# A change to a kernel

A Trainium2 kernel in raw Bass. Each change is traced through the code before it is run; then its result is given, and at the end why.

## The inputs

From the reference program:

~~~python
kernel_name = 'mk_flamingo_gated_d1_seqx_r4_667d55'
~~~

The reference program's inputs, by name, type and shape:

~~~text
x: float32 [8, 112, 256]
ctx_1024: float32 [8, 375, 256]
g_xattn: float32 [1]
g_ffn: float32 [1]
L0_xattn_Wq: float32 [256, 256]
L0_xattn_bq: float32 [256]
L0_xattn_Wk: float32 [256, 256]
L0_xattn_bk: float32 [256]
L0_xattn_Wv: float32 [256, 256]
L0_xattn_bv: float32 [256]
L0_xattn_Wo: float32 [256, 256]
L0_xattn_bo: float32 [256]
L0_ffn_gate_w: float32 [256, 8]
L0_ffn_gate_b: float32 [8]
L0_ffn_sw1: float32 [1, 256, 512]
L0_ffn_sb1: float32 [1, 512]
L0_ffn_sw2: float32 [1, 256, 256]
L0_ffn_sb2: float32 [1, 256]
L0_ffn_rw1: float32 [8, 256, 512]
L0_ffn_rb1: float32 [8, 512]
L0_ffn_rw2: float32 [8, 256, 256]
L0_ffn_rb2: float32 [8, 256]
~~~

## The kernel

This version passes the check below. Parts that the changes do not touch are left out, as marked.

~~~python
from contextlib import ExitStack
import concourse.bass as bass
from concourse import mybir
BF16 = mybir.dt.bfloat16
I32 = mybir.dt.int32
U32 = mybir.dt.uint32
F32 = mybir.dt.float32
F32R = mybir.dt.float32r
ALU = mybir.AluOpType
ACT = mybir.ActivationFunctionType
AX = mybir.AxisListType
B, S, D = 8, 112, 256
HEADS, HD = 16, 16
KC = D // 128
TOK = B * S
HALF = TOK // 2
G = 4
NG = HEADS // G
E = 9
ER = 8
F = 256
PIECES = 3
PW = 512
EPS = 1e-5
NEG = -1e30
LEAST = -3e38
PART = 128
TOP = 2
NT = TOP * TOK // PART + ER - 1
POOL_SUMS = (0, 3, 6)
XG = 4
NV = 4
def block_kernel(nc, x, ctxT, wqT, wkT, wvT, woT, bqk, bvo, gates, gate_w, gate_b, w_all, b_routed,
                 b1_shared, b2_shared, out):
    with ExitStack() as ctx:
        def sb(name, shape, dt=F32, scope=ctx):
            return scope.enter_context(nc.sbuf_tensor(name, shape, dt))
        def sem(name):
            return ctx.enter_context(nc.semaphore(name))
        x_sb = sb("x_sb", [S, B, D])
        w_hi = sb("w_hi", [128, E * PIECES * PW], F32R)
        w_lo = sb("w_lo", [128, E * PIECES * PW], F32R)
        ident = sb("ident", [128, 128])
        gate_cols = sb("gate_cols", [128, 2])
        tanh_gate = sb("tanh_gate", [128, 2])
        stats = sb("stats", [S, B, 6])
        meanvar = sb("meanvar", [S, B, 2])
        std = sb("std", [S, B])
# ... lines 49 to 65 left out
        sums = sb("sums", [S, HEADS], scope=att)
# ... lines 67 to 93 left out
        first = sb("first", [S, B])
        hot = sb("hot", [S, TOP, B, ER])
        both = sb("both", [S, 2 * B, ER], BF16)
        rank = sb("rank", [S, B, ER])
        before = sb("before", [S, S], BF16)
        ones_b = sb("ones_b", [S, 128], BF16)
        iota_j = sb("iota_j", [128, ER, 7])
# ... lines 101 to 143 left out
        gg = sb("gg", [128, 2, F])
        x_flat = x_sb[:, :, :].rearrange("p b d -> p (b d)")
        acc = x2n
        route = ctx.enter_context(ExitStack())
# ... lines 148 to 163 left out
        x_rows = nc.dram_tensor("x_rows", [TOK, D], F32, kind="Internal").ap()
        y_rows = nc.dram_tensor("y_rows", [TOP * TOK + NT * PART, D], F32, kind="Internal").ap()
        bank = [ctx.enter_context(nc.psum_tensor(f"bank{n}", [128, 512], F32)) for n in range(8)]
        def grid(t, p, n, w):
            return t[0:p, 0:n * w].rearrange("p (n w) -> p n w", n=n)
# ... lines 169 to 189 left out
        s_st2 = sem("meanvars_ready")
        s_st, s_stats, s_std, s_rstd, s_xh = (
            sem("stats_ready"), sem("meanvar_ready"), sem("std_ready"), sem("rstd_ready"), sem("xhat_ready"))
        s_xt, s_xts = sem("xhat_transposed"), sem("xhatT_ready")
# ... lines 194 to 200 left out
            sem("probs_ready"), sem("sums_ready"))
        s_pt, s_pts, s_pv = sem("probs_transposed"), sem("pT_ready"), sem("pv_done")
        s_rs, s_re, s_rt, s_rts = (
            sem("rsum_ready"), sem("rexp_ready"), sem("rsum_transposed"), sem("rT_ready"))
# ... lines 205 to 234 left out
        def head_rows(h):
            return slice(HD * (h % 8), HD * (h % 8) + HD)
        @block.sync
        def _(sp):
            def load_x(n):
                half = slice(n * B // 2, (n + 1) * B // 2)
                sp.dma_start(x_sb[:, half, :], x[:, half, :]).then_inc(s_x[n], 16)
            def load_ctx(n):
                half = slice(n * HALF, (n + 1) * HALF)
                sp.dma_start(ctxT_sb[:, :, half], ctxT[:, :, half]).then_inc(s_ctx[n], 16)
# ... lines 245 to 255 left out
            def load_keys(p, h):
                g = h // G
                sp.dma_start(k_diag[head_rows(h), g::2, h % G, bass.ds(p % 2 * 2, 2), :],
                             kT[head_rows(h), :, bass.ds(p * (2 * S), 2 * S)]).then_inc(s_kd[g], 16)
            def load_weights(e, j):
                sp.wait_ge(s_wlo, PIECES * (e - 1) + j + 1)
                sp.dma_start(raw[:, j, :], w_all[bass.ds(PIECES * e + j, 1)].rearrange("a p n -> (a p) n"))\
                    .then_inc(s_raw[j], 16)
            def load_ahead(p, first=False, more=True):
                for b in range(2):
                    for g in range(NG):
                        if g:
                            load_weights(2 * p + 1 + b, g - 1)
                        if more and b == 0:
                            for h in (2 * g, 2 * g + 1):
                                if h % G == 0:
                                    if not first:
                                        sp.wait_ge(s_sc, NG * (2 * p - 1) + h // G + 3)
                                    sp.wait_ge(s_kd[h // G], 16 * G * (p + 1))
                                load_keys(p + 1, h)
# ... lines 276 to 311 left out
        def _(pool):
# ... lines 313 to 321 left out
            def split(e, j):
                    at = bass.ds(PW * (PIECES * e + j), PW)
                    pool.wait_ge(s_whi, PIECES * e + j + 1)
                    nc.gpsimd.tensor_tensor(w_lo[:, at], raw[:, j, :], w_hi[:, at], ALU.subtract)\
                        .then_inc(s_wlo, 1)
            def shift(b, g):
                pool.wait_ge(s_mk, NG * b + g + 1)
                nc.gpsimd.tensor_tensor(sc_sb[:, g % 2, :, :], sc_sb[:, g % 2, :, :],
                                        rowmax[:, g % 2, :].unsqueeze(2).to_broadcast([S, G, S]), ALU.subtract)\
                    .then_inc(s_sh, 1)
# ... lines 332 to 353 left out
            nc.gpsimd.memset(both[:, 0:B, :], 0.0)
            nc.gpsimd.memset(before[:, :], 1.0)
            nc.gpsimd.memset(less[:, :, :], 1.0).then_inc(s_fc, 1)
            pool.wait_ge(s_fc, 3)
            nc.gpsimd.affine_select(out=before[:, :], in_=before[:, :], compare_op=ALU.is_gt, fill=0.0,
                                    base=0, pattern=[[1, S]], channel_multiplier=-1)
            nc.gpsimd.affine_select(out=less[:, :, :], in_=less[:, :, :], compare_op=ALU.is_gt, fill=0.0,
# ... lines 361 to 377 left out
            def gather(t):
                if t >= XG:
                    pool.wait_ge(s_xtp, t - XG + 1)
                nc.gpsimd.indirect_dma_start(
                    xg[:, t % XG, :], None, x_rows, bass.IndirectOffsetOnAxis(ap=tok_i[:, t:t + 1], axis=0),
                    bounds_check=TOK - 1).then_inc(s_xg[t % XG], 16)
            def scatter(t):
                pool.wait_ge(s_yo, t + 1)
                nc.gpsimd.indirect_dma_start(
                    y_rows, bass.IndirectOffsetOnAxis(ap=row_i[:, t:t + 1], axis=0), ye[:, t % 2, :], None,
                    bounds_check=TOP * TOK + NT * PART - 1).then_inc(s_yw[t % 2], 16)
            pool.wait_ge(s_idx, 1)
# ... lines 390 to 397 left out
            for n, b in enumerate(POOL_SUMS):
# ... lines 399 to 401 left out
                pool.wait_ge(s_psum, n + 1)
                nc.gpsimd.tensor_tensor(acc[:, b, :], acc[:, b, :], x_sb[:, b, :], ALU.add).then_inc(s_fin[b], 1)
        @block.tensor
        def _(pe):
            def keep_clock(n, ps=bank[7]):
                for _ in range(n):
                    nc.tensor.matmul(ps[:, 0:256], ident[:, :], ident[:, :].unsqueeze(1).to_broadcast([128, 2, 128]),
                                     start=True, stop=True)
            def project(ps, w, rhs, m, n):
                for k in range(KC):
                    last = nc.tensor.matmul(ps[:, 0:HALF], w[:, k, m * 128:(m + 1) * 128],
                                            rhs[:, k, n * HALF:(n + 1) * HALF], start=(k == 0), stop=(k == KC - 1))
                return last
            def keys(n):
                pe.wait_ge(s_ctx[n], 16)
                if n:
                    pe.wait_ge(s_xts, KC)
                for m in range(KC):
                    project(bank[2 * n + m], wk_sb, ctxT_sb, m, n).then_inc(s_k, 1)
            def turn_xhat(n):
                for b in range(4 * n, 4 * n + 4):
                    pe.wait_ge(s_xh, b + 1)
                    for k in range(KC):
                        mm = nc.tensor.transpose(bank[2 * n + 2 + k][:, (b % 4) * S:(b % 4 + 1) * S],
                                                 xhat[:, b, k * 128:(k + 1) * 128], ident[0:S, 0:S])
                mm.then_inc(s_xt, 1)
            def queries(n):
                pe.wait_ge(s_xts, KC * (n + 1))
                for m in range(KC):
                    if n:
                        pe.wait_ge(s_kt, KC + m + 1)
                    project(bank[4 - 2 * n + m], wq_sb, xhatT, m, 0).then_inc(s_q, 1)
            def values(p):
                if p >= 2:
                    pe.wait_ge(s_vs, p - 1)
                for b in (2 * p, 2 * p + 1):
                    for k in range(KC):
                        mm = nc.tensor.matmul(bank[6 + p % 2][0:S, (b % 2) * D:(b % 2 + 1) * D],
                                              ctxT_sb[:, k, b * S:(b + 1) * S], wv_sb[:, k, :],
                                              start=(k == 0), stop=(k == KC - 1))
                mm.then_inc(s_v, 1)
# ... lines 443 to 452 left out
            def scores(b, g, first):
                if g % 2 == 0:
                    pe.wait_ge(s_qn[g // 2], b + 1)
                pe.wait_ge(s_kd[g % 2], 16 * G * (b // 2 + 1))
                if not (first and g < 2):
                    pe.wait_ge(s_mk, NG * b + g - 1)
                nc.tensor.matmul(sc_ps[g % 2], q_now[:, g // 2, :],
                                 k_diag[:, g, :, bass.ds(b % 4, 1), :].rearrange("p h o s -> p h (o s)"),
                                 start=True, stop=True).then_inc(s_sc, 1)
            def turn(b, g, first):
                pe.wait_ge(s_ex, NG * b + g + 1)
                if not (first and g < 2):
                    pe.wait_ge(s_pts, NG * b + g - 1)
                for h in range(G):
                    mm = nc.tensor.transpose(pT_ps[g % 2][:, h, :], probs[:, g, h, :], ident[0:S, 0:S])
                mm.then_inc(s_pt, 1)
# ... lines 469 to 481 left out
            def turn_rsum(b, first):
                pe.wait_ge(s_re, b + 1)
                if not first:
                    pe.wait_ge(s_rts, b)
                for k in range(KC):
                    mm = nc.tensor.transpose(rT_ps[:, k, :],
                                             rexp[:, 8 * k:8 * k + 8, :].rearrange("p a d -> p (a d)"),
                                             ident[0:S, 0:S])
                mm.then_inc(s_rt, 1)
            def out_proj(b, first):
                pe.wait_ge(s_on, b + 1)
                if first:
                    pe.wait_ge(s_wo, 16)
                    pe.wait_ge(s_vs, B // 2)
                else:
                    pe.wait_ge(s_yb, b)
                for k in range(KC):
                    mm = nc.tensor.matmul(y_ps, oT_sb[:, k, :], wo_sb[:, k, :], start=(k == 0), stop=(k == KC - 1))
                mm.then_inc(s_y, 1)
            def attend(i, now=True, more=True, last=True, second=False, third=False):
                for g in range(NG):
                    if now and g:
                        scores(i, g, False)
                    if not now and g == 1:
                        keep_clock(4)
                    if last and g == 1:
                        out_proj(i - 2, third)
                    turn(i - 1, g, second)
                    if g:
                        pv(i - 1, g - 1, second)
                turn_rsum(i - 1, second)
                if more:
                    scores(i + 1, 0, False)
                pv(i - 1, NG - 1, second)
            pe.wait_ge(s_kt, KC)
            scores(0, 0, True)
# ... lines 518 to 527 left out
            scores(1, 0, False)
            attend(1, last=False, second=True)
            attend(2, third=True)
            with pe.Fori(3, B - 1) as i:
# ... lines 532 to 556 left out
            SHARED = (E - 1) * PIECES * PW
            def shared_up(n, between=None):
                pe.wait_ge(s_x2lo, 2 * (n + 1))
                for m in range(KC):
                    for half in range(2):
                        if between and m and half:
                            between()
                        if n == 0:
# ... lines 565 to 567 left out
                        for k in range(KC):
                            at = SHARED + k * PW + half * F + m * 128
                            terms = ((w_hi, x2T_hi), (w_hi, x2T_lo), (w_lo, x2T_hi))
                            for i, (w, xt) in enumerate(terms):
                                mm = nc.tensor.matmul(bank[2 * m + half][:, 0:HALF], w[:, at:at + 128],
                                                      xt[:, k, n * HALF:(n + 1) * HALF],
                                                      start=(k == 0 and i == 0), stop=(k == KC - 1 and i == 2))
                        mm.then_inc(s_us, 1)
            def count_pairs():
                pe.wait_ge(s_fc, 4)
                pe.wait_ge(s_hot, 1)
                for b in range(B):
                    mm = nc.tensor.matmul(cnt_ps, ones_b[:, :], both[:, B + b, :], start=(b == 0), stop=(b == B - 1))
                mm.then_inc(s_cnt, 1)
                nc.tensor.matmul(pos_ps, before[:, :], both[:, B:, :], start=True, stop=False)
                for back in range(1, B):
                    mm = nc.tensor.matmul(pos_ps, ones_b[:, 0:S], both[:, B - back:2 * B - back, :],
                                          start=False, stop=(back == B - 1))
                mm.then_inc(s_pos, 1)
# ... lines 587 to 589 left out
            def shared_down(n):
                pe.wait_ge(s_gsl, 2 * (n + 1))
                for p in (2 * n, 2 * n + 1):
                    if p == 3:
                        pe.wait_ge(s_idx, 1)
                    for b in (2 * p, 2 * p + 1):
                        ps = bank[4 + p][0:S, (b % 2) * D:(b % 2 + 1) * D]
                        t = slice(b * S, (b + 1) * S)
                        for k in range(KC):
                            at = SHARED + KC * PW + k * D
                            terms = ((gs_hi, w_hi), (gs_hi, w_lo), (gs_lo, w_hi))
                            for i, (g, w) in enumerate(terms):
                                mm = nc.tensor.matmul(ps, g[:, k, t], w[:, at:at + D],
                                                      start=(k == 0 and i == 0), stop=(k == KC - 1 and i == 2))
                    mm.then_inc(s_ys, 1)
            pe.wait_ge(s_slot, 1)
# ... lines 606 to 612 left out
            def split_product(ps, par, sel, parts_hi, parts_lo, col, width, bias_at):
                nc.tensor.matmul(ps, sel[:, par, :].to_broadcast([128, 128]), bias[:, bias_at:bias_at + width],
                                 start=True, stop=False)
                for k in range(KC):
                    rh = w_hi[:, bass.ds(col + k * width, width)]
                    rl = w_lo[:, bass.ds(col + k * width, width)]
                    nc.tensor.matmul(ps, parts_hi[:, par, k, :], rh, start=False, stop=False)
                    nc.tensor.matmul(ps, parts_hi[:, par, k, :], rl, start=False, stop=False)
                    mm = nc.tensor.matmul(ps, parts_lo[:, par, k, :], rh, start=False, stop=(k == KC - 1))
                return mm
            def turn_x(t, n, first):
                par = n % 2
                pe.wait_ge(s_xg[n], (t // XG + 1) * 16)
                if not first:
                    pe.wait_ge(s_xtl, t - 1)
                for k in range(KC):
                    mm = nc.tensor.transpose(xt_ps[par][:, k, :], xg[:, n, k * 128:(k + 1) * 128], ident[:, :])
                mm.then_inc(s_xtp, 1)
            def up(t, par, col, first):
                pe.wait_ge(s_xtl, t + 1)
                if not first:
                    pe.wait_ge(s_gg, t - 1)
                split_product(h_ps[par][:, :], par, sel_up, xT_hi, xT_lo, col, 2 * F, 0).then_inc(s_h, 1)
            def turn_g(t, par, first):
                pe.wait_ge(s_gg, t + 1)
                if not first:
                    pe.wait_ge(s_gtl, t - 1)
                for k in range(2):
                    mm = nc.tensor.transpose(gt_ps[par][:, k, :], gg[:, par, k * 128:(k + 1) * 128], ident[:, :])
                mm.then_inc(s_gt, 1)
            def down(t, par, col, first):
                pe.wait_ge(s_gtl, t + 1)
                if not first:
                    pe.wait_ge(s_yo, t - 1)
                split_product(ye_ps[par][:, 0:D], par, sel_down, gT_hi, gT_lo, col + 2 * PW, D, 2 * F).then_inc(s_ye, 1)
            def column(t):
                return pe.value_load(tile_col[0:1, bass.ds(t, 1)], min_val=0, max_val=(ER - 1) * PIECES * PW)
            def tile_step(t, n, at, first=False, second=False, third=False, more=True):
                par = n % 2
                if more:
                    turn_x(t + 1, (n + 1) % XG, first)
                up(t, par, at[n] if n in at else column(t), first or second)
                if more and n + 1 < XG:
                    at[n + 1] = column(t + 1)
                if second:
                    pe.wait_ge(s_yse, B // 2)
                if not first:
                    turn_g(t - 1, 1 - par, second or third)
                if not (first or second):
                    down(t - 2, par, at[n - 2] if n - 2 in at else column(t - 2), third)
            keep_clock(3, bank[1])
# ... lines 664 to 668 left out
            tile_step(0, 0, at, first=True)
            tile_step(1, 1, at, second=True)
            tile_step(2, 2, at, third=True)
            tile_step(3, 3, at)
# ... lines 673 to 682 left out
        def _(act):
# ... lines 684 to 686 left out
            def root(lo, hi, nth):
                act.wait_ge(s_stats, nth)
                nc.scalar.activation(std[:, lo:hi], std[:, lo:hi], ACT.Sqrt).then_inc(s_std, 1)
            root(0, B // 2, 1)
            act.wait_ge(s_bqk, 16)
            def take_keys(n):
                for m in range(KC):
                    act.wait_ge(s_k, 2 * n + m + 1)
                    nc.scalar.activation(kT[:, m, n * HALF:(n + 1) * HALF], bank[2 * n + m][:, 0:HALF], ACT.Identity,
                                         bias=bqk_sb[:, 1, m:m + 1]).then_inc(s_kt, 1)
            def take_xhatT(n):
                act.wait_ge(s_xt, n + 1)
                if n:
                    act.wait_ge(s_q, KC)
                for k in range(KC):
                    nc.scalar.activation(xhatT[:, k, :], bank[2 * n + 2 + k][:, 0:HALF],
                                         ACT.Copy).then_inc(s_xts, 1)
            def take_queries(b, k, first=False):
                if not first:
                    act.wait_ge(s_sc, NG * (b - 1) + 2 * k + 2)
                nc.scalar.activation(q_now[:, k, :], qT[:, k, bass.ds(b * S, S)], ACT.Copy).then_inc(s_qn[k], 1)
            def take_qT(n):
                for m in range(KC):
                    if n == 0 and m:
                        act.wait_ge(s_qt, 1)
                        take_queries(0, 0, first=True)
                    act.wait_ge(s_q, 2 * n + m + 1)
                    nc.scalar.activation(qT[:, m, n * HALF:(n + 1) * HALF], bank[4 - 2 * n + m][:, 0:HALF],
                                         ACT.Identity, bias=bqk_sb[:, 0, m:m + 1]).then_inc(s_qt, 1)
            def take_values(b):
                for par in range(2):
                    ins = nc.scalar.activation(
                        v_pad[:, :, par, par, :],
                        v_sb[:, bass.ds(b, 1), :].rearrange("p o (a q d) -> p (o a) q d", q=2, d=HD)[:, :, par, :],
                        ACT.Copy)
                ins.then_inc(s_vp, 1)
            def exps(b, g, first):
                act.wait_ge(s_sh, NG * b + g + 1)
                if not first:
                    act.wait_ge(s_pt, NG * (b - 1) + g + 1)
                    act.wait_ge(s_sum, NG * (b - 1) + g + 1)
                nc.scalar.activation(probs[:, g, :, :], sc_sb[:, g % 2, :, :], ACT.Exp, scale=HD ** -0.5)\
                    .then_inc(s_ex, 1)
            def take_pT(b, g, first):
                act.wait_ge(s_pt, NG * b + g + 1)
                if not (first and g < 2):
                    act.wait_ge(s_pv, NG * b + g - 1)
                nc.scalar.activation(pT_sb[:, g % 2, :, :], pT_ps[g % 2], ACT.Copy).then_inc(s_pts, 1)
            def round_weights(e, j):
                act.wait_ge(s_raw[j], 16 * (e + 1))
                nc.scalar.activation(w_hi[:, bass.ds(PW * (PIECES * e + j), PW)], raw[:, j, :], ACT.Copy)\
                    .then_inc(s_whi, 1)
            def take_rT(b, first):
                act.wait_ge(s_rt, b + 1)
                if not first:
                    act.wait_ge(s_on, b)
                nc.scalar.activation(rT_sb[:, :, :], rT_ps, ACT.Copy).then_inc(s_rts, 1)
            def attend(i, now=True, before=True, more=True, first=False, second=False):
                for g in range(NG):
                    if before:
                        take_pT(i - 1, g, second)
                    if g == NG - 1 and before:
                        take_rT(i - 1, second)
                    if g == 0 and before:
                        exps(i - 1, NG - 1, second)
                    if g and now:
                        exps(i, g - 1, first)
                    if g >= 2 and more:
                        take_queries(i + 1, g - 2)
                    if g < PIECES:
                        round_weights(i, g)
                if before:
                    act.wait_ge(s_pv, NG * i)
                if now:
                    take_values(i)
            take_keys(0)
            root(B // 2, B, 2)
            take_xhatT(0)
            act.wait_ge(s_gates, 16)
            nc.scalar.activation(tanh_gate[:, :], gate_cols[:, :], ACT.Tanh).then_inc(s_tg, 1)
            take_qT(0)
            act.wait_ge(s_qt, KC)
            take_queries(0, 1, first=True)
            take_keys(1)
            take_xhatT(1)
            exps(0, 0, True)
            round_weights(0, 0)
            exps(0, 1, True)
            round_weights(0, 1)
            take_queries(1, 0)
            take_qT(1)
            exps(0, 2, True)
            round_weights(0, 2)
            take_queries(1, 1)
            act.wait_ge(s_vs, B // 2)
            act.wait_ge(s_const, 5)
            act.wait_ge(s_qt, 2 * KC)
            take_values(0)
            attend(1, second=True)
            with act.Fori(2, B - 1) as i:
                attend(i)
            attend(B - 1, more=False)
            attend(B, now=False, more=False)
            nc.scalar.preload_act_table(ACT.Sqrt)
            root(0, B, 3)
            nc.scalar.preload_act_table(ACT.Exp)
            for n in range(2):
                act.wait_ge(s_x2t, n + 1)
                for k in range(KC):
                    src, at = bank[2 * n + k][:, 0:HALF], slice(n * HALF, (n + 1) * HALF)
                    nc.scalar.activation(x2T[:, k, at], src, ACT.Copy).then_inc(s_x2t32, 1)
            act.wait_ge(s_gl, 32)
            for n in range(2):
                for k in range(KC):
                    src, at = bank[2 * n + k][:, 0:HALF], slice(n * HALF, (n + 1) * HALF)
                    nc.scalar.activation(x2T_hi[:, k, at], src, ACT.Copy).then_inc(s_x2hi, 1)
                act.wait_ge(s_lgt, n + 1)
                nc.scalar.activation(lgT[:, n * HALF:(n + 1) * HALF], bank[4 + n][0:ER, 0:HALF], ACT.Identity,
                                     bias=gb_sb[:, :]).then_inc(s_lgts, 1)
            act.wait_ge(s_b, 48)
            nc.scalar.activation(b1s_half[:, :], b1s[:, 0:KC], ACT.Copy, scale=0.5).then_inc(s_tha, 1)
            act.wait_ge(s_gexp, 1)
            nc.scalar.activation(pg[:, :, :], pg[:, :, :], ACT.Exp).then_inc(s_gexp, 1)
            act.wait_ge(s_tha, 1)
            def shared_parts(t):
                m, a, b, u = t % 2, a_sh[t % 2], b_sh[t % 2], u_sh[t % 2]
                act.wait_ge(s_us, 2 * t + 1)
                if t == 1:
                    act.wait_ge(s_xr, 32)
                if t >= 2:
                    act.wait_ge(s_gs, t - 1)
                nc.scalar.activation(b, bank[2 * m][:, 0:HALF], ACT.Tanh, bias=b1s_half[:, m:m + 1],
                                     scale=0.5).then_inc(s_tha, 1)
                nc.scalar.activation(a, bank[2 * m][:, 0:HALF], ACT.Identity, bias=b1s_half[:, m:m + 1],
                                     scale=0.5)
                act.wait_ge(s_tha, t + 2)
                nc.scalar.activation(u, b, ACT.Copy, bias=1.0).then_inc(s_aa, 1)
                act.wait_ge(s_us, 2 * t + 2)
                act.wait_ge(s_aa, t + 1)
                nc.scalar.activation(b, bank[2 * m + 1][:, 0:HALF], ACT.Identity,
                                     bias=b1s[:, KC + m:KC + m + 1]).then_inc(s_bb, 1)
            def shared_high(t):
                m, at = t % 2, slice(t // 2 * HALF, (t // 2 + 1) * HALF)
                act.wait_ge(s_gs, t + 1)
                nc.scalar.activation(gs_hi[:, m, at], g_sh[:, m, at], ACT.Copy).then_inc(s_gsh, 1)
            shared_parts(0)
            for t in range(1, 4):
                shared_parts(t)
                shared_high(t - 1)
            shared_high(3)
            def take_x(t, par, first):
                act.wait_ge(s_xtp, t + 1)
                if not first:
                    act.wait_ge(s_h, t - 1)
                nc.scalar.activation(xT_hi[:, par, :, :], xt_ps[par], ACT.Copy).then_inc(s_xth, 1)
            def tanh_a(t, par, first):
                act.wait_ge(s_h, t + 1)
                if not first:
                    act.wait_ge(s_ug, t - 1)
                nc.scalar.activation(th[:, par, :], h_ps[par][:, 0:F], ACT.Tanh, scale=0.5).then_inc(s_th, 1)
            def take_g(t, par, first):
                act.wait_ge(s_gt, t + 1)
                if not first:
                    act.wait_ge(s_ye, t - 1)
                nc.scalar.activation(gT_hi[:, par, :, :], gt_ps[par], ACT.Copy).then_inc(s_gth, 1)
            def weigh(t, par, first):
                act.wait_ge(s_ye, t + 1)
                if not first:
                    act.wait_ge(s_yw[par], (t // 2) * 16)
                nc.scalar.activation(ye[:, par, :], ye_ps[par][:, 0:D], ACT.Copy, scale=slot_w[:, bass.ds(t, 1)])\
                    .then_inc(s_yo, 1)
            def tile_step(t, par, first=False, second=False, third=False, fourth=False, more=True, now=True):
                if now:
                    if more:
                        take_x(t + 1, 1 - par, first)
                    tanh_a(t, par, first or second)
                if not first:
                    take_g(t - 1, 1 - par, second or third)
                if not (first or second):
                    weigh(t - 2, par, third or fourth)
            act.wait_ge(s_idx, 1)
            act.wait_ge(s_sw, 1)
            act.wait_ge(s_bias, 32)
            take_x(0, 0, True)
            tile_step(0, 0, first=True)
            tile_step(1, 1, second=True)
            tile_step(2, 0, third=True)
            tile_step(3, 1, fourth=True)
            with act.Fori(4, NT - 1, 2) as t:
                tile_step(t, 0)
                tile_step(t + 1, 1)
            tile_step(NT - 1, 0, more=False)
            tile_step(NT, 1, now=False)
            weigh(NT - 1, 0, False)
        @block.vector
        def _(dve):
            def norm(src, dst, lo, hi, nth, before):
                for b in range(lo, hi):
                    dve.wait_ge(s_st, before + b - lo + 1)
                    nc.vector.bn_aggr(meanvar[:, b, :], stats[:, b, :]).then_inc(s_st2, 1)
                dve.wait_ge(s_st2, before + hi - lo)
                nc.vector.tensor_scalar(std[:, lo:hi], meanvar[:, lo:hi, 1], EPS, None, ALU.add).then_inc(s_stats, 1)
                dve.wait_ge(s_std, nth)
                nc.vector.reciprocal(rstd[:, lo:hi], std[:, lo:hi]).then_inc(s_rstd, 1)
                dve.wait_ge(s_rstd, nth)
                for b in range(lo, hi):
                    nc.vector.tensor_scalar(dst[:, b, :], src[:, b, :], meanvar[:, b, 0:1], rstd[:, b:b + 1],
                                            ALU.subtract, ALU.mult).then_inc(s_xh, 1)
            for n in range(2):
                lo, hi = n * B // 2, (n + 1) * B // 2
                dve.wait_ge(s_x[n], 16)
                for b in range(lo, hi):
                    nc.vector.bn_stats(stats[:, b, :], x_sb[:, b, :]).then_inc(s_st, 1)
                norm(x_sb, xhat, lo, hi, n + 1, lo)
            dve.wait_ge(s_bvo, 16)
            dve.wait_ge(s_xt, 1)
            def add_bv(p):
                dve.wait_ge(s_v, p + 1)
                nc.vector.tensor_tensor(v_sb[:, 2 * p:2 * p + 2, :], grid(bank[6 + p % 2], S, 2, D),
                                        bvo_sb[:, 0:1, :].to_broadcast([S, 2, D]), ALU.add).then_inc(s_vs, 1)
            def mask_scores(g):
                for h in range(G):
                    ins = nc.vector.tensor_tensor_reduce(
                        out=sc_sb[:, g % 2, h, :], in0=sc_ps[g % 2][:, h, :], in1=mask[:, :], scale=1.0,
                        scalar=LEAST, op0=ALU.add, op1=ALU.max, accum_out=rowmax[:, g % 2, h:h + 1])
                ins.then_inc(s_mk, 1)
            def sum_probs(b, g):
                dve.wait_ge(s_ex, NG * b + g + 1)
                nc.vector.tensor_reduce(sums[:, G * g:G * g + G], probs[:, g, :, :], AX.X, ALU.add)\
                    .then_inc(s_sum, 1)
            def recip_sums(b, first):
                dve.wait_ge(s_sum, NG * (b + 1))
                nc.vector.reciprocal(rsum[:, :], sums[:, :]).then_inc(s_rs, 1)
                dve.wait_ge(s_rs, b + 1)
                if not first:
                    dve.wait_ge(s_rt, b)
                nc.vector.tensor_copy(rexp[:, :, :], rsum[:, :].unsqueeze(2).to_broadcast([S, HEADS, HD]))\
                    .then_inc(s_re, 1)
            def norm_outputs(b, first):
                dve.wait_ge(s_rts, b + 1)
                dve.wait_ge(s_pv, NG * (b + 1))
                if not first:
                    dve.wait_ge(s_y, b)
                nc.vector.tensor_tensor(oT_sb[:, :, :], oT_ps, rT_sb[:, :, :], ALU.mult).then_inc(s_on, 1)
            def residual(b):
                at = bass.ds(b, 1)
                dve.wait_ge(s_y, b + 1)
                nc.vector.tensor_tensor(y_sb[:, :], y_ps, bvo_sb[:, 1, :], ALU.add).then_inc(s_yb, 1)
                dve.wait_ge(s_yb, b + 1)
                xb = x_sb[:, at, :].rearrange("p o d -> p (o d)")
                nc.vector.scalar_tensor_tensor(out=xb, in0=y_sb[:, :], scalar=tanh_gate[0:S, 0:1], in1=xb,
                                               op0=ALU.mult, op1=ALU.add).then_inc(s_x2, 1)
                dve.wait_ge(s_x2, b + 1)
                nc.vector.bn_stats(stats[:, at, :].rearrange("p o d -> p (o d)"), xb).then_inc(s_st, 1)
            def attend(i, now=True, before=True, last=True, first=False, second=False):
                for g in range(NG):
                    if now:
                        dve.wait_ge(s_sc, NG * i + g + 1)
                    if now and g >= 2:
                        sum_probs(i, g - 2)
                    elif before and g < 2:
                        sum_probs(i - 1, g + 2)
                    if now:
                        mask_scores(g)
                    if g == 1 and before:
                        recip_sums(i - 1, second)
                    if g == 2 and last:
                        residual(i - 2)
                if before:
                    norm_outputs(i - 1, second)
            dve.wait_ge(s_tg, 1)
            dve.wait_ge(s_const, 4)
            add_bv(0)
            add_bv(1)
            for g in range(NG):
                dve.wait_ge(s_sc, g + 1)
                if g >= 2:
                    sum_probs(0, g - 2)
                mask_scores(g)
            add_bv(2)
            add_bv(3)
            attend(1, last=False, second=True)
            with dve.Fori(2, B) as i:
                attend(i)
            attend(B, now=False)
            residual(B - 1)
            norm(x_sb, x2n, 0, B, 3, B)
            dve.wait_ge(s_b, 48)
            nc.vector.tensor_copy(b_hi[:, :], b_raw[:, :]).then_inc(s_brow, 1)
            dve.wait_ge(s_brow, 1)
            nc.vector.tensor_tensor(b_lo[:, :], b_raw[:, :], b_hi[:, :], ALU.subtract).then_inc(s_brow, 1)
            steps = [0]
            def step(ins):
                steps[0] += 1
                ins.then_inc(s_chain, 1)
                dve.wait_ge(s_chain, steps[0])
            def over_e(t):
                return t.unsqueeze(2).to_broadcast([S, B, ER])
            dve.wait_ge(s_fc, 4)
            step(nc.vector.tensor_scalar(late[:, 0:1], row8[:, :], ER - 0.5, -float(ER), ALU.is_ge, ALU.mult))
            step(nc.vector.tensor_tensor(row8[:, :], row8[:, :], late[:, 0:1], ALU.add))
            dve.wait_ge(s_lg, 1)
            step(nc.vector.tensor_reduce(gsum[:, :], lg_ps, AX.X, ALU.max))
            nc.vector.tensor_tensor(pg[:, :, :], lg_ps, over_e(gsum[:, :]), ALU.subtract).then_inc(s_gexp, 1)
            dve.wait_ge(s_gexp, 2)
            step(nc.vector.scalar_tensor_tensor(out=eq[:, :, :], in0=pg[:, :, :], scalar=1.0, in1=rank[:, :, :],
                                                op0=ALU.is_equal, op1=ALU.mult))
            step(nc.vector.tensor_reduce(first[:, :], eq[:, :, :], AX.X, ALU.min))
            step(nc.vector.tensor_tensor(hot[:, 0, :, :], eq[:, :, :], over_e(first[:, :]), ALU.is_equal))
            step(nc.vector.scalar_tensor_tensor(out=pg2[:, :, :], in0=hot[:, 0, :, :], scalar=-4.0,
                                                in1=pg[:, :, :], op0=ALU.mult, op1=ALU.add))
            step(nc.vector.tensor_reduce(top[:, 1, :], pg2[:, :, :], AX.X, ALU.max))
            step(nc.vector.tensor_tensor(eq[:, :, :], pg2[:, :, :], over_e(top[:, 1, :]), ALU.is_equal))
            step(nc.vector.tensor_tensor(eq[:, :, :], eq[:, :, :], rank[:, :, :], ALU.mult))
            step(nc.vector.tensor_reduce(first[:, :], eq[:, :, :], AX.X, ALU.min))
            step(nc.vector.tensor_tensor(hot[:, 1, :, :], eq[:, :, :], over_e(first[:, :]), ALU.is_equal))
            nc.vector.tensor_tensor(both[:, B:, :], hot[:, 0, :, :], hot[:, 1, :, :], ALU.add).then_inc(s_hot, 1)
            step(nc.vector.tensor_reduce(gsum[:, :], pg[:, :, :], AX.X, ALU.add))
            step(nc.vector.reciprocal(top[:, 0, :], gsum[:, :]))
            step(nc.vector.tensor_tensor(top[:, 1, :], top[:, 1, :], top[:, 0, :], ALU.mult))
            KB = TOP * B
            top16 = top[:, :, :].rearrange("p k b -> p (k b)")
            step(nc.vector.tensor_copy(top_hi[:, :], top16))
            nc.vector.tensor_copy(vals[:, :, 2], top_hi[:, :].bitcast(F32))
            nc.vector.tensor_tensor(vals[:, :, 3], top16, top_hi[:, :].bitcast(F32), ALU.subtract)
            def shared_low(t):
                m, at = t % 2, slice(t // 2 * HALF, (t // 2 + 1) * HALF)
                dve.wait_ge(s_gsh, t + 1)
                nc.vector.tensor_tensor(gs_lo[:, m, at], g_sh[:, m, at], gs_hi[:, m, at], ALU.subtract)\
                    .then_inc(s_gsl, 1)
            dve.wait_ge(s_cnt, 1)
            step(nc.vector.tensor_tensor(cnt_gt[:, :, :], iota_j[:, :, :],
                                         cnt_ps.unsqueeze(2).to_broadcast([128, ER, 7]), ALU.is_lt))
            step(nc.vector.tensor_reduce(tiles[:, :], cnt_gt[:, :, :], AX.X, ALU.add))
            step(nc.vector.tensor_tensor(t_less[:, :, :], less[:, :, :],
                                         tiles[:, :].unsqueeze(1).to_broadcast([128, ER, ER]), ALU.mult))
            step(nc.vector.tensor_reduce(tile0[:, :], t_less[:, :, :], AX.X, ALU.add))
            dve.wait_ge(s_pos, 1)
            step(nc.vector.scalar_tensor_tensor(out=slots[:, :, :],
                                                in0=tile0[0:S, :].unsqueeze(1).to_broadcast([S, B, ER]),
                                                scalar=float(PART), in1=pos_ps, op0=ALU.mult, op1=ALU.add))
            for k in range(TOP):
                last = nc.vector.tensor_tensor(slot_e[:, k, :, :], hot[:, k, :, :], slots[:, :, :], ALU.mult)
            step(last)
            nc.vector.tensor_reduce(slot[:, :], slot_e[:, :, :, :].rearrange("p k b e -> p (k b) e"), AX.X, ALU.add)\
                .then_inc(s_slot, 1)
            dve.wait_ge(s_slot, 1)
            step(nc.vector.tensor_scalar(slot_ti[:, :], slot[:, :], PART / 2 - 0.5, 1.0 / PART, ALU.subtract, ALU.mult))
            step(nc.vector.tensor_copy(slot_t[:, :], slot_ti[:, :]))
            step(nc.vector.scalar_tensor_tensor(out=slot_p[:, :], in0=slot_t[:, :], scalar=-float(PART),
                                                in1=slot[:, :], op0=ALU.mult, op1=ALU.add))
            step(nc.vector.tensor_tensor(eq_t[:, :, :], iota_tok[:, :].unsqueeze(1).to_broadcast([S, KB, NT]),
                                         slot_t[:, :].unsqueeze(2).to_broadcast([S, KB, NT]), ALU.is_equal))
            nc.vector.tensor_tensor(tile_val[:, :, :, :], eq_t[:, :, :].unsqueeze(2).to_broadcast([S, KB, NV, NT]),
                                    vals[:, :, :].unsqueeze(3).to_broadcast([S, KB, NV, NT]), ALU.mult).then_inc(s_tv, 1)
            shared_low(0)
            shared_low(1)
            nc.vector.tensor_tensor(slot_hot[:, :, :], iota_p[:, :].unsqueeze(1).to_broadcast([S, KB, PART]),
                                    slot_p[:, :].unsqueeze(2).to_broadcast([S, KB, PART]), ALU.is_equal).then_inc(s_tv, 1)
            step(nc.vector.tensor_tensor(t_ge[:, :, :], iota_t[:, :, :],
                                         tile0[:, :].unsqueeze(1).to_broadcast([128, NT, ER]), ALU.is_ge))
            step(nc.vector.tensor_reduce(tile_e[:, :], t_ge[:, :, :], AX.X, ALU.add))
            step(nc.vector.tensor_scalar(tile_e[:, :], tile_e[:, :], -1.0, None, ALU.add))
            nc.vector.tensor_scalar(tile_col[0:1, 0:NT], tile_e[0:1, :], float(PIECES * PW), None, ALU.mult).then_inc(s_te, 1)
            nc.vector.tensor_scalar(e_hot[:, 0:NT], tile_e[:, :], row8[:, 0:1], None, ALU.is_equal).then_inc(s_te, 1)
            shared_low(2)
            shared_low(3)
            dve.wait_ge(s_map, 1)
            step(nc.vector.tensor_copy(smap[:, :, :], map_ps))
            nc.vector.tensor_scalar(late[:, :], smap[:, 1, :], TOK - 0.5, -float(TOK), ALU.is_ge, ALU.mult)
            step(nc.vector.scalar_tensor_tensor(out=empty[:, :], in0=smap[:, 0, :], scalar=1.0, in1=dump[:, :],
                                                op0=ALU.subtract, op1=ALU.mult))
            nc.vector.tensor_tensor(tok_i[:, 0:NT], late[:, :], smap[:, 1, :], ALU.add)
            nc.vector.tensor_tensor(row_i[:, 0:NT], empty[:, :], smap[:, 1, :], ALU.add).then_inc(s_idx, 1)
            step(nc.vector.tensor_tensor(slot_w[:, 0:NT], smap[:, 2, :], smap[:, 3, :], ALU.add))
            nc.vector.tensor_scalar(slot_w[:, 0:NT], slot_w[:, 0:NT], tanh_gate[:, 1:2], None, ALU.mult)\
                .then_inc(s_sw, 1)
            dve.wait_ge(s_xr, 32)
            for p in range(B // 2):
                dve.wait_ge(s_ys, p + 1)
                nc.vector.tensor_tensor(acc[:, 2 * p:2 * p + 2, :], grid(bank[4 + p], S, 2, D),
                                        b2s[:, :].unsqueeze(1).to_broadcast([S, 2, D]), ALU.add).then_inc(s_yse, 1)
            dve.wait_ge(s_yse, B // 2)
            def add_shared(b):
                at = bass.ds(b * D, D)
                nc.vector.scalar_tensor_tensor(out=x_flat[:, at], in0=x2n_all[0:S, at], scalar=tanh_gate[0:S, 1:2],
                                               in1=x_flat[:, at], op0=ALU.mult, op1=ALU.add).then_inc(s_xs, 1)
            def take_x(t, par, first):
                if not first:
                    dve.wait_ge(s_h, t - 1)
                nc.vector.tensor_copy(sel_up[:, par, :], e_hot[:, bass.ds(t, 1)])
                dve.wait_ge(s_xth, t + 1)
                nc.vector.tensor_tensor(xT_lo[:, par, :, :], xt_ps[par], xT_hi[:, par, :, :], ALU.subtract)\
                    .then_inc(s_xtl, 1)
            def gate(t, par, first):
                dve.wait_ge(s_th, t + 1)
                nc.vector.scalar_tensor_tensor(out=ug[:, par, :], in0=th[:, par, :], scalar=1.0,
                                               in1=h_ps[par][:, 0:F], op0=ALU.add, op1=ALU.mult).then_inc(s_ug, 1)
                dve.wait_ge(s_ug, t + 1)
                if not first:
                    dve.wait_ge(s_gt, t - 1)
                nc.vector.scalar_tensor_tensor(out=gg[:, par, :], in0=ug[:, par, :], scalar=0.5,
                                               in1=h_ps[par][:, F:2 * F], op0=ALU.mult, op1=ALU.mult).then_inc(s_gg, 1)
            def take_g(t, par, first=False):
                if not first:
                    dve.wait_ge(s_ye, t - 1)
                nc.vector.tensor_copy(sel_down[:, par, :], e_hot[:, bass.ds(t, 1)])
                dve.wait_ge(s_gth, t + 1)
                nc.vector.tensor_tensor(gT_lo[:, par, :, :], gt_ps[par], gT_hi[:, par, :, :], ALU.subtract)\
                    .then_inc(s_gtl, 1)
            def tile_step(t, par, first=False, second=False, third=False, more=True):
                if more:
                    take_x(t + 1, 1 - par, first)
                gate(t, par, first or second)
                if not first:
                    take_g(t - 1, 1 - par, second or third)
            dve.wait_ge(s_bias, 32)
            take_x(0, 0, True)
            tile_step(0, 0, first=True)
            tile_step(1, 1, second=True)
            tile_step(2, 0, third=True)
            tile_step(3, 1)
            assert (NT - 5) // 2 == B
            with dve.Fori(4, NT - 1, 2) as t:
                tile_step(t, 0)
                tile_step(t + 1, 1)
                add_shared(t // 2 - 2)
            tile_step(NT - 1, 0, more=False)
            take_g(NT - 1, 0)
            dve.wait_ge(s_xs, B)
            for n, b in enumerate(b for b in range(B) if b not in POOL_SUMS):
                dve.wait_ge(s_yback[b], 16)
                nc.vector.tensor_tensor(acc[:, b, :], y_back[:, 0, b, :], y_back[:, 1, b, :], ALU.add)\
                    .then_inc(s_rsum, 1)
                dve.wait_ge(s_rsum, n + 1)
                nc.vector.tensor_tensor(acc[:, b, :], acc[:, b, :], x_sb[:, b, :], ALU.add).then_inc(s_fin[b], 1)
def kernel(**inputs):
    import numpy as np
    import concourse.bacc as bacc
    from concourse.bass_utils import run_bass_kernel_spmd
    def rows(a):
        return np.ascontiguousarray(a.reshape(KC, 128, -1).transpose(1, 0, 2))
    a = {k: np.asarray(v) for k, v in inputs.items()}
    w1 = np.concatenate([a["L0_ffn_rw1"], a["L0_ffn_sw1"]])
    w2 = np.concatenate([a["L0_ffn_rw2"], a["L0_ffn_sw2"]])
    w1 = w1.reshape(E, KC, 128, 2 * F)
    w2 = w2.reshape(E, 1, KC, 128, D).transpose(0, 1, 3, 2, 4).reshape(E, 1, 128, KC * D)
    ctx = a["ctx_1024"][:, :S, :].transpose(2, 0, 1).reshape(D, TOK)
    arrays = {
        "x": np.ascontiguousarray(a["x"].transpose(1, 0, 2)),
        "ctxT": rows(ctx),
        "wqT": rows(a["L0_xattn_Wq"].T), "wkT": rows(a["L0_xattn_Wk"].T),
        "wvT": rows(a["L0_xattn_Wv"].T), "woT": rows(a["L0_xattn_Wo"].T),
        "bqk": np.ascontiguousarray(np.stack([a["L0_xattn_bq"], a["L0_xattn_bk"]]).reshape(2, KC, 128).transpose(2, 0, 1)),
        "bvo": np.stack([a["L0_xattn_bv"], a["L0_xattn_bo"]]),
        "gates": np.concatenate([a["g_xattn"], a["g_ffn"]]),
        "gate_w": rows(a["L0_ffn_gate_w"]),
        "gate_b": a["L0_ffn_gate_b"].reshape(ER, 1),
        "w_all": np.ascontiguousarray(np.concatenate([w1, w2], axis=1).reshape(E * PIECES, 128, PW)),
        "b_routed": np.ascontiguousarray(np.concatenate([a["L0_ffn_rb1"], a["L0_ffn_rb2"]], axis=1)),
        "b1_shared": np.ascontiguousarray(a["L0_ffn_sb1"].reshape(2 * KC, 128).T),
        "b2_shared": a["L0_ffn_sb2"].reshape(D),
    }
    nc = bacc.Bacc("TRN2", target_bir_lowering=False, num_devices=1)
    aps = [nc.dram_tensor(f"in_{n}", v.shape, F32, kind="ExternalInput").ap() for n, v in arrays.items()]
    out = nc.dram_tensor("out", (B, S, D), F32, kind="ExternalOutput").ap()
    block_kernel(nc, *aps, out)
    r = run_bass_kernel_spmd(nc, [{f"in_{n}": v for n, v in arrays.items()}], core_ids=[0])
    return r.results[0]["out"]
~~~

## The check

Each version is built for the chip and then run in the instruction-level simulator with its race detector on. The run must end, and the outputs must be finite and agree with the reference within bounds. A version can fail by a data race, a semaphore race, a deadlock, NaN or inf, wrong values, a read of memory that it has not written, or a refusal by the build. The simulator fills memory that was never written with NaN and refuses most reads of bytes that still belong to an earlier tile. The race detector takes semaphore waits and drains, with what follows from them, as order. Queue order serves between TensorE's matmuls and transposes, except in the row-tile case below; on another engine it does not order a compute instruction's write after an earlier compute instruction's read, whatever the distance. It also counts as data races, when nothing orders them, two engines on one PSUM bank and 32-partition quadrant, reads included; two matmuls from different row tiles of one tiling mode into one bank and quadrant; and two Pool instructions in which different Q7 cores both read or both write the same 16 partitions, the cores being counted from each operand's start partition. A wait on an engine's compute instruction covers its earlier compute instructions. Most reads of SBUF or PSUM bytes last written under another tensor's name are refused, padding included.

## Change 1, to the kernel above

~~~diff
--- before.py
+++ after.py
@@ -917,6 +917,7 @@
             def recip_sums(b, first):
                 dve.wait_ge(s_sum, NG * (b + 1))
                 nc.vector.reciprocal(rsum[:, :], sums[:, :]).then_inc(s_rs, 1)
+            def spread_sums(b, first):
                 dve.wait_ge(s_rs, b + 1)
                 if not first:
                     dve.wait_ge(s_rt, b)
@@ -928,20 +929,25 @@
                 if not first:
                     dve.wait_ge(s_y, b)
                 nc.vector.tensor_tensor(oT_sb[:, :, :], oT_ps, rT_sb[:, :, :], ALU.mult).then_inc(s_on, 1)
-            def residual(b):
-                at = bass.ds(b, 1)
+            def add_bo(b):
                 dve.wait_ge(s_y, b + 1)
                 nc.vector.tensor_tensor(y_sb[:, :], y_ps, bvo_sb[:, 1, :], ALU.add).then_inc(s_yb, 1)
+            def residual(b):
                 dve.wait_ge(s_yb, b + 1)
-                xb = x_sb[:, at, :].rearrange("p o d -> p (o d)")
+                xb = x_sb[:, bass.ds(b, 1), :].rearrange("p o d -> p (o d)")
                 nc.vector.scalar_tensor_tensor(out=xb, in0=y_sb[:, :], scalar=tanh_gate[0:S, 0:1], in1=xb,
                                                op0=ALU.mult, op1=ALU.add).then_inc(s_x2, 1)
+            def take_stats(b):
+                at = bass.ds(b, 1)
                 dve.wait_ge(s_x2, b + 1)
-                nc.vector.bn_stats(stats[:, at, :].rearrange("p o d -> p (o d)"), xb).then_inc(s_st, 1)
+                nc.vector.bn_stats(stats[:, at, :].rearrange("p o d -> p (o d)"),
+                                   x_sb[:, at, :].rearrange("p o d -> p (o d)")).then_inc(s_st, 1)
             def attend(i, now=True, before=True, last=True, first=False, second=False):
                 for g in range(NG):
                     if now:
                         dve.wait_ge(s_sc, NG * i + g + 1)
+                    if g == 2 and before:
+                        spread_sums(i - 1, second)
                     if now and g >= 2:
                         sum_probs(i, g - 2)
                     elif before and g < 2:
@@ -951,9 +957,13 @@
                     if g == 1 and before:
                         recip_sums(i - 1, second)
                     if g == 2 and last:
+                        add_bo(i - 2)
+                    if g == 3 and last:
                         residual(i - 2)
                 if before:
                     norm_outputs(i - 1, second)
+                if last:
+                    take_stats(i - 2)
             dve.wait_ge(s_tg, 1)
             dve.wait_ge(s_const, 4)
             add_bv(0)
@@ -969,7 +979,9 @@
             with dve.Fori(2, B) as i:
                 attend(i)
             attend(B, now=False)
+            add_bo(B - 1)
             residual(B - 1)
+            take_stats(B - 1)
             norm(x_sb, x2n, 0, B, 3, B)
             dve.wait_ge(s_b, 48)
             nc.vector.tensor_copy(b_hi[:, :], b_raw[:, :]).then_inc(s_brow, 1)
~~~

### Trace

1. The diff, in order.
 - `recip_sums` is cut after the reciprocal. The rest becomes `spread_sums` (`s_rs`, `s_rt`, `rsum`, `rexp`, `s_re`).
 - The old `residual` becomes `add_bo` (`s_y`, `y_ps`, `y_sb`, `s_yb`), `residual` (`s_yb`, `y_sb`, `x_sb`, `s_x2`) and `take_stats` (`s_x2`, `x_sb`, `stats`, `s_st`).
 - In `attend`, `spread_sums(i - 1)` runs at g == 2 before `sum_probs`.
 - `add_bo(i - 2)` runs at g == 2, `residual(i - 2)` at g == 3, and `take_stats(i - 2)` after `norm_outputs(i - 1)`.
 - After `attend(B, now=False)` the three parts run in turn for b = 7. No buffer, shape or semaphore is new.

2. The new Vector order for a middle trip, i = 4.
 - g=0: wait `s_sc` 17, `sum_probs(3,2)`, mask 0.
 - g=1: wait `s_sc` 18, `sum_probs(3,3)`, mask 1, `recip_sums(3)`.
 - g=2: wait `s_sc` 19, `spread_sums(3)`, `sum_probs(4,0)`, mask 2, `add_bo(2)`.
 - g=3: wait `s_sc` 20, `sum_probs(4,1)`, mask 3, `residual(2)`.
 - Then `norm_outputs(3)` and `take_stats(2)`.

3. Can `sum_probs(4,0)` overwrite `sums[:, 0:4]` while `reciprocal(rsum, sums)` for b=3 still reads? Queue order does not order that write after the read. Between them stands `spread_sums(3)`, which begins with `dve.wait_ge(s_rs, b + 1)`, i.e. `s_rs` >= 4, the fourth reciprocal. The spread call sits above the `sum_probs` branch in the loop body, so the wait comes first. Had it been placed below, this would be a race; as written the pair is ordered.

4. Reads in the other direction: `recip_sums(3)` waits `s_sum` >= 16, which is all four sums of b=3, the last at g=1 just before. `spread_sums` reads `rsum` only after `s_rs` >= 4. Both read-after-write pairs have a completion wait.

5. Is `rsum` safe from the next reciprocal? `recip_sums(4)` at i=5, g=1 writes `rsum`, read by the copy of `spread_sums(3)`. That copy raises `s_re` to 4. `turn_rsum(3)` waits for it and raises `s_rt` to 4, `take_rT(3)` waits for that and raises `s_rts` to 4, and `norm_outputs(3)` waits `s_rts` >= 4 at the end of i=4. The chain closes the overwrite. `rexp` itself is guarded by `s_rt` >= b: at b=3 this is 3, so `turn_rsum(2)` has finished. For b=0 `first` is true and nothing has read `rexp`.

6. Deadlock question: `s_re` now comes only after the Vector wait for `s_sc` 4i+3. Does the tensor engine need `s_re` before issuing `scores(i,2)`? In its `attend(i)`, scores 1, 2 and 3 are issued inside the g loop, and `turn_rsum(i - 1)` follows the loop.
 - At i=4, `scores(4,2)` waits `s_mk` >= 17, given by mask 0. `scores(4,3)` waits 18, given by mask 1 before the spread.
 - `turn(3,1)` and `turn(3,2)` need `s_ex` 14 and 15, whose `s_sum` waits are 10 and 11, met earlier.
 - `out_proj(2)` needs `s_on` 3 and `s_yb` 2, both from Vector `attend(3)` at the latest.
 - `pv` is left out, but no printed increment that precedes it is removed.
 The score waits are satisfiable.

7. Scalar side of the same question: `take_rT(i - 1)` stands at g=3, before `exps(i,2)`. Vector at g=2 needs `s_ex` 4i+1 (`exps(i,0)`, Scalar g=1), and at g=3 needs 4i+2 (`exps(i,1)`, Scalar g=2). Both precede `take_rT`. Vector reaches `s_ex` 4i+3 only in the next `attend` (g=0). `take_rT(3)` wants `s_rt` 4, hence `s_re` 4, supplied at Vector g=2. No cycle forms.

8. First trips. `attend(1, last=False, second=True)` does `recip_sums(0)`, `spread_sums(0, True)` and `norm_outputs(0, True)`, with no `add_bo`, residual or stats. At i=2, `add_bo(0)` waits `s_y` 1 from `out_proj(0)`, which the tensor engine issues at g=1 of `attend(2, third=True)`. It needs `s_on` 1, given at the end of Vector `attend(1)`. `residual(0)` waits `s_yb` 1 and `take_stats(0)` waits `s_x2` 1.

9. Last trips. `attend(8, now=False)`: g=0 and g=1 take the `elif`, summing b=7 groups 2 and 3. Then `recip_sums(7)`, at g=2 `spread_sums(7)` and `add_bo(6)`, at g=3 `residual(6)`, then `norm_outputs(7)` and `take_stats(6)`. Afterwards come `add_bo(7)`, `residual(7)` and `take_stats(7)`. Every b from 0 to 7 appears exactly once for each part, so `s_yb`, `s_x2` and the second batch of `s_st` each gain 8.

10. Could `add_bo(b+1)` overwrite `y_sb` while `residual(b)` reads it? `residual(2)` in i=4 raises `s_x2` to 3. `take_stats(2)` waits `s_x2` >= 3 before the end of i=4, and `add_bo(3)` comes at g=2 of i=5. At the tail, `take_stats(6)` waits 7 before `add_bo(7)`. Closed everywhere.

11. PSUM: `add_bo` keeps its read of `y_ps` at g=2, after the spread as before. `out_proj(b)` waits `s_yb` b, so the next product cannot write under that read. The bank assignment lines are left out. Still, the order of `s_re`, then the `y_ps` read, then `s_on` is unchanged, so waits leaning on it keep their meaning. `take_stats`, now behind `norm_outputs`, touches only SBUF.

12. `take_stats` moved behind `s_on`: its operands are `x_sb[:, b]` and `stats[:, b]`. The write to `x_sb` is covered by `s_x2`. The final `norm(x_sb, x2n, 0, B, 3, B)` waits `s_st` 9 to 16 before each `bn_aggr`, matching the in-order increments. Each earlier `bn_aggr` read of `stats` raised `s_st2`, which was waited for in the first norms.

13. Masks: `mask_scores(g)` rewrites `sc_sb[g % 2]` after the `s_ex` wait inside `sum_probs`; that call still directly precedes it. The `xb` rewrite inside `take_stats` is the same view built again with the same `bass.ds(b, 1)`, so shapes stay [112, 256] and [112, 6]. Omitted parts of `shared_up` are not involved in the moved code.

14. Weighing: no fault turned up. The riskiest new placement is `sum_probs(i,0)` writing `sums` with the reciprocal split off earlier; `dve.wait_ge(s_rs, b + 1)` at the head of `spread_sums`, ahead of it, closes that. The later `s_re` is the second risk, closed by `turn_rsum` following all four score groups. The forecast is that this version passes.

Verdict before the run: it passes the check (chance of passing: 95 in 100).

### Result

The version passed the check.

## Why change 1 passed

A near version failed with a data race:

~~~text
RaceCondition: Single-core race (core 0)
WRITE(sums) without proper synchronization with prior op READ(sums) which is DVE instruction #85, but this WRITE is only synchronized with DVE instructions through #76.
Prior Instruction I-2673 : DVE Reciprocal wait:S[sums_ready]>=4 out=[dt.float32@rsum_set:[[16, 112], [1, 16]]] in=[dt.float32@sums_set:[[16, 112], [1, 16]]]  update:S[rsum_ready]++1
Current Instruction I-2676 : DVE TensorReduce wait:S[probs_ready]>=5 out=[dt.float32@sums_set:[[16, 112], [1, 4]]] in=[dt.float32@probs_set:[[1792, 112], [112, 4], [1, 112]]] op=AluOpType.add axis=AxisListType.X  update:S[sums_ready]++1
~~~

From that version to this one:

~~~diff
--- before.py
+++ after.py
@@ -947,10 +947,10 @@
                     if now:
                         dve.wait_ge(s_sc, NG * i + g + 1)
+                    if g == 2 and before:
+                        spread_sums(i - 1, second)
                     if now and g >= 2:
                         sum_probs(i, g - 2)
                     elif before and g < 2:
                         sum_probs(i - 1, g + 2)
-                    if g == 2 and before:
-                        spread_sums(i - 1, second)
                     if now:
                         mask_scores(g)
~~~

The place most likely to break is the gap opened between the reciprocal and its wait. `recip_sums` now ends after `nc.vector.reciprocal(rsum[:, :], sums[:, :])`, while `sum_probs(i, 0)` later writes `sums[:, 0:4]`. In this version `spread_sums(i - 1, second)` stands above the `sum_probs` branch at g == 2. Its first line, `dve.wait_ge(s_rs, b + 1)`, therefore precedes that write and covers the reciprocal's read.

The near version issued `spread_sums` below the branch. Its message names the reciprocal with `sums_ready` >= 4, which is b = 0, and the TensorReduce with `probs_ready` >= 5, which is `sum_probs(1, 0)`. The write was synchronized only through #76, and the read is #85. The `probs_ready` wait covers the Scalar engine's Exp and gives no completion of that reciprocal. In the kernel before the change, the same wait sat inside `recip_sums` at g == 1, ahead of the write.

The deciding rule comes from the stated check and the message: on the Vector engine, queue order does not order a write after an earlier read. The Trainium skill's Vector engine page measures only a same-engine read after write. Whether the near version would give wrong data on a chip is not run.

The trace in hindsight. The forecast was right. Step 3 decided it: it asked whether `sum_probs(4,0)` could overwrite `sums[:, 0:4]`, closed that with the `s_rs` wait, and noted that placing the call below `sum_probs` "would be a race", which the near version's message shows at i = 1. Step 6 left `pv` unseen and step 11 left the bank assignment unseen; both rested on unchanged or printed order rather than on a guess. The pass settles, for the simulator, the doubt about a cycle through the later `s_re` and the reuse of `rsum` and `y_sb`.

To carry over. When a Vector helper is split so that an instruction and the completion wait after it separate, list each write that now falls between them and check that the wait still comes before any write to that instruction's inputs.
